# Issuing the interleaved step loop in program order on four engines with a manual schedule

A Trainium2 kernel in Tile, reviewed for correctness before it was run.

## The reference

~~~python
import numpy as np
import jax
import jax.numpy as jnp
def _softmax(x, axis=-1):
    return jax.nn.softmax(x, axis=axis)
def _gelu(x):
    return jax.nn.gelu(x, approximate=True)
def _silu(x):
    return jax.nn.silu(x)
def _sigmoid(x):
    return jax.nn.sigmoid(x)
def _layernorm(x, axis=-1, eps=1e-05):
    m = jnp.mean(x, axis=axis, keepdims=True)
    v = jnp.var(x, axis=axis, keepdims=True)
    return (x - m) / jnp.sqrt(v + eps)
def _scatter_add(tgt, idx, src, axis=0):
    return tgt.at[idx].add(src)
def _segment_sum(src, seg, n):
    return jax.ops.segment_sum(src, seg, n)
kernel_name = 'mk_adaln_d1_jaxref_r8_81eb31'
def setup_inputs(seed: int=0):
    np.random.seed(seed)
    _w = jnp.asarray
    def _L0_attn_setup():
        import jax, jax.numpy as jnp
        import numpy as np
        NUM_HEADS = 4
        CHUNK = 64
        GATE_NORM = 16.0
        EPS = 1e-05
        def _xavier(key, fan_in, fan_out):
            gain = 2.0 ** (-2.5)
            limit = gain * np.sqrt(6.0 / (fan_in + fan_out))
            return jax.random.uniform(key, (fan_in, fan_out), jnp.float32, -limit, limit)
        def _to_chunks(t, B, H, NC, C):
            d = t.shape[-1]
            return t.reshape(B, H, NC, C, d).transpose(2, 0, 1, 3, 4)
        def _gla_forward(x, Wq, Wk, Wv, Wg, gk_w1, gk_w2, gk_b2, g_norm_w, Wo):
            B, L, D = x.shape
            H = NUM_HEADS
            C = CHUNK
            NC = L // C
            q = x @ Wq
            k = x @ Wk
            v = x @ Wv
            gk = jax.nn.log_sigmoid(x @ gk_w1 @ gk_w2 + gk_b2) / GATE_NORM
            def split_heads(t):
                return t.reshape(B, L, H, -1).transpose(0, 2, 1, 3)
            q, k, v, gk = map(split_heads, (q, k, v, gk))
            dk = q.shape[-1]
            scale = dk ** (-0.5)
            qc = _to_chunks(q, B, H, NC, C)
            kc = _to_chunks(k, B, H, NC, C)
            vc = _to_chunks(v, B, H, NC, C)
            gc = _to_chunks(gk, B, H, NC, C)
            Bcum = jnp.cumsum(gc, axis=3)
            causal = jnp.tril(jnp.ones((C, C), jnp.float32))
            def step(Hst, inp):
                qi, ki, vi, bi = inp
                qg = qi * jnp.exp(bi) * scale
                kg = ki * jnp.exp(-bi)
                o_inter = jnp.einsum('bhcd,bhde->bhce', qg, Hst)
                A = jnp.einsum('bhtd,bhsd->bhts', qg, kg) * causal
                o_intra = jnp.einsum('bhts,bhse->bhte', A, vi)
                b_last = bi[:, :, -1:, :]
                kH = ki * jnp.exp(b_last - bi)
                H_new = jnp.exp(b_last).transpose(0, 1, 3, 2) * Hst + jnp.einsum('bhcd,bhce->bhde', kH, vi)
                return (H_new, o_inter + o_intra)
            dv = v.shape[-1]
            H0 = jnp.zeros((B, H, dk, dv), jnp.float32)
            _, oc = jax.lax.scan(step, H0, (qc, kc, vc, Bcum))
            o = oc.transpose(1, 2, 0, 3, 4).reshape(B, H, L, dv)
            o = o.transpose(0, 2, 1, 3)
            rms = jnp.sqrt(jnp.mean(o * o, axis=-1, keepdims=True) + EPS)
            o_n = o / rms * g_norm_w
            g = (x @ Wg).reshape(B, L, H, dv)
            o = o_n * g * jax.nn.sigmoid(g)
            return o.reshape(B, L, H * dv) @ Wo
        key = jax.random.key(seed)
        ks = jax.random.split(key, 8)
        B, L, D = (4, 256, 128)
        Dk, Dv, R = (128, 256, 16)
        x = jax.random.normal(ks[0], (B, L, D), jnp.float32)
        return {'x': x, 'Wq': _xavier(ks[1], D, Dk), 'Wk': _xavier(ks[2], D, Dk), 'Wv': _xavier(ks[3], D, Dv), 'Wg': _xavier(ks[4], D, Dv), 'gk_w1': _xavier(ks[5], D, R), 'gk_w2': _xavier(ks[6], R, Dk), 'gk_b2': jnp.zeros((Dk,), jnp.float32), 'g_norm_w': jnp.ones((Dv // NUM_HEADS,), jnp.float32), 'Wo': _xavier(ks[7], Dv, D)}
    _L0_attn_in = _L0_attn_setup()
    def _L0_ffn_setup():
        import jax, jax.numpy as jnp
        import numpy as np
        D_MODEL = 128
        N_HEADS = 16
        HEAD_DIM = D_MODEL // N_HEADS
        KV_LATENT = 64
        N_EXPERTS = 4
        D_HIDDEN = 4 * D_MODEL
        B, T = (2, 128)
        def rmsnorm(x, w, eps=1e-06):
            return w * (x * jax.lax.rsqrt(jnp.mean(x * x, axis=-1, keepdims=True) + eps))
        def layernorm(x, g, b, eps=1e-05):
            mu = jnp.mean(x, axis=-1, keepdims=True)
            var = jnp.mean((x - mu) ** 2, axis=-1, keepdims=True)
            return (x - mu) * jax.lax.rsqrt(var + eps) * g + b
        def apply_rope(x):
            t, d = (x.shape[2], x.shape[3])
            half = d // 2
            pos = jnp.arange(t, dtype=x.dtype)[:, None]
            inv_freq = 1.0 / 10000.0 ** (jnp.arange(half, dtype=x.dtype) / half)
            ang = pos * inv_freq[None, :]
            sin, cos = (jnp.sin(ang), jnp.cos(ang))
            x1, x2 = (x[..., :half], x[..., half:])
            return jnp.concatenate([x1 * cos - x2 * sin, x1 * sin + x2 * cos], axis=-1)
        def mla_attention(x, Wq, Wdkv, Wuk, Wuv, Wo, ln_g, ln_b):
            b, t, _ = x.shape
            q = (x @ Wq.T).reshape(b, t, N_HEADS, HEAD_DIM).transpose(0, 2, 1, 3)
            latent = layernorm(x @ Wdkv.T, ln_g, ln_b)
            k = (latent @ Wuk.T).reshape(b, t, N_HEADS, HEAD_DIM).transpose(0, 2, 1, 3)
            v = (latent @ Wuv.T).reshape(b, t, N_HEADS, HEAD_DIM).transpose(0, 2, 1, 3)
            q = apply_rope(q)
            k = apply_rope(k)
            scores = jnp.einsum('bhqd,bhkd->bhqk', q, k) / np.sqrt(HEAD_DIM)
            causal = jnp.tril(jnp.ones((t, t), dtype=bool))
            scores = jnp.where(causal, scores, -jnp.inf)
            attn = jax.nn.softmax(scores, axis=-1)
            out = jnp.einsum('bhqk,bhkd->bhqd', attn, v).transpose(0, 2, 1, 3).reshape(b, t, D_MODEL)
            return out @ Wo.T
        def moe(x, gate_w, gate_b, W1, b1, W2, b2):
            logits = x @ gate_w.T + gate_b
            top = jnp.argmax(logits, axis=-1)
            onehot = jax.nn.one_hot(top, N_EXPERTS, dtype=x.dtype)
            h = jax.nn.relu(jnp.einsum('btd,ehd->bteh', x, W1) + b1)
            y = jnp.einsum('bteh,edh->bted', h, W2) + b2
            return jnp.einsum('bted,bte->btd', y, onehot)
        key = jax.random.key(seed)
        ks = jax.random.split(key, 16)
        s = lambda fan_in: 1.0 / np.sqrt(fan_in)
        return {'x': jax.random.normal(ks[0], (B, T, D_MODEL), jnp.float32), 'norm1_w': jnp.ones((D_MODEL,), jnp.float32), 'norm2_w': jnp.ones((D_MODEL,), jnp.float32), 'Wq': jax.random.normal(ks[1], (D_MODEL, D_MODEL), jnp.float32) * s(D_MODEL), 'Wdkv': jax.random.normal(ks[2], (KV_LATENT, D_MODEL), jnp.float32) * s(D_MODEL), 'Wuk': jax.random.normal(ks[3], (D_MODEL, KV_LATENT), jnp.float32) * s(KV_LATENT), 'Wuv': jax.random.normal(ks[4], (D_MODEL, KV_LATENT), jnp.float32) * s(KV_LATENT), 'Wo': jax.random.normal(ks[5], (D_MODEL, D_MODEL), jnp.float32) * s(D_MODEL), 'ln_g': jnp.ones((KV_LATENT,), jnp.float32), 'ln_b': jnp.zeros((KV_LATENT,), jnp.float32), 'gate_w': jax.random.normal(ks[6], (N_EXPERTS, D_MODEL), jnp.float32) * s(D_MODEL), 'gate_b': jnp.zeros((N_EXPERTS,), jnp.float32), 'W1': jax.random.normal(ks[7], (N_EXPERTS, D_HIDDEN, D_MODEL), jnp.float32) * s(D_MODEL), 'b1': jnp.zeros((N_EXPERTS, D_HIDDEN), jnp.float32), 'W2': jax.random.normal(ks[8], (N_EXPERTS, D_MODEL, D_HIDDEN), jnp.float32) * s(D_HIDDEN), 'b2': jnp.zeros((N_EXPERTS, D_MODEL), jnp.float32)}
    _L0_ffn_in = _L0_ffn_setup()
    _L0_c = _w((lambda *s: np.random.randn(*s).astype(np.float32) * 0.05)(32, 128))
    _L0_wmod = _w((lambda *s: np.random.randn(*s).astype(np.float32) * 0.05)(128, 6 * 128) * 128 ** (-0.5))
    _d = {'L0_attn_x': _L0_attn_in['x'], 'L0_attn_Wq': _L0_attn_in['Wq'], 'L0_attn_Wk': _L0_attn_in['Wk'], 'L0_attn_Wv': _L0_attn_in['Wv'], 'L0_attn_Wg': _L0_attn_in['Wg'], 'L0_attn_gk_w1': _L0_attn_in['gk_w1'], 'L0_attn_gk_w2': _L0_attn_in['gk_w2'], 'L0_attn_gk_b2': _L0_attn_in['gk_b2'], 'L0_attn_g_norm_w': _L0_attn_in['g_norm_w'], 'L0_attn_Wo': _L0_attn_in['Wo'], 'L0_ffn_norm1_w': _L0_ffn_in['norm1_w'], 'L0_ffn_norm2_w': _L0_ffn_in['norm2_w'], 'L0_ffn_Wq': _L0_ffn_in['Wq'], 'L0_ffn_Wdkv': _L0_ffn_in['Wdkv'], 'L0_ffn_Wuk': _L0_ffn_in['Wuk'], 'L0_ffn_Wuv': _L0_ffn_in['Wuv'], 'L0_ffn_Wo': _L0_ffn_in['Wo'], 'L0_ffn_ln_g': _L0_ffn_in['ln_g'], 'L0_ffn_ln_b': _L0_ffn_in['ln_b'], 'L0_ffn_gate_w': _L0_ffn_in['gate_w'], 'L0_ffn_gate_b': _L0_ffn_in['gate_b'], 'L0_ffn_W1': _L0_ffn_in['W1'], 'L0_ffn_b1': _L0_ffn_in['b1'], 'L0_ffn_W2': _L0_ffn_in['W2'], 'L0_ffn_b2': _L0_ffn_in['b2'], 'L0_c': _L0_c, 'L0_wmod': _L0_wmod}
    _x0 = _d['L0_attn_x']
    _d['L0_attn_x'] = jax.random.normal(jax.random.fold_in(jax.random.key(seed), 1), (32, 256, 128), dtype=_x0.dtype)
    del _x0
    return _d
def reference(L0_attn_x, L0_attn_Wq, L0_attn_Wk, L0_attn_Wv, L0_attn_Wg, L0_attn_gk_w1, L0_attn_gk_w2, L0_attn_gk_b2, L0_attn_g_norm_w, L0_attn_Wo, L0_ffn_norm1_w, L0_ffn_norm2_w, L0_ffn_Wq, L0_ffn_Wdkv, L0_ffn_Wuk, L0_ffn_Wuv, L0_ffn_Wo, L0_ffn_ln_g, L0_ffn_ln_b, L0_ffn_gate_w, L0_ffn_gate_b, L0_ffn_W1, L0_ffn_b1, L0_ffn_W2, L0_ffn_b2, L0_c, L0_wmod):
    def _L0_attn_ref(x, Wq, Wk, Wv, Wg, gk_w1, gk_w2, gk_b2, g_norm_w, Wo):
        import jax, jax.numpy as jnp
        import numpy as np
        NUM_HEADS = 4
        CHUNK = 64
        GATE_NORM = 16.0
        EPS = 1e-05
        def _xavier(key, fan_in, fan_out):
            gain = 2.0 ** (-2.5)
            limit = gain * np.sqrt(6.0 / (fan_in + fan_out))
            return jax.random.uniform(key, (fan_in, fan_out), jnp.float32, -limit, limit)
        def _to_chunks(t, B, H, NC, C):
            d = t.shape[-1]
            return t.reshape(B, H, NC, C, d).transpose(2, 0, 1, 3, 4)
        def _gla_forward(x, Wq, Wk, Wv, Wg, gk_w1, gk_w2, gk_b2, g_norm_w, Wo):
            B, L, D = x.shape
            H = NUM_HEADS
            C = CHUNK
            NC = L // C
            q = x @ Wq
            k = x @ Wk
            v = x @ Wv
            gk = jax.nn.log_sigmoid(x @ gk_w1 @ gk_w2 + gk_b2) / GATE_NORM
            def split_heads(t):
                return t.reshape(B, L, H, -1).transpose(0, 2, 1, 3)
            q, k, v, gk = map(split_heads, (q, k, v, gk))
            dk = q.shape[-1]
            scale = dk ** (-0.5)
            qc = _to_chunks(q, B, H, NC, C)
            kc = _to_chunks(k, B, H, NC, C)
            vc = _to_chunks(v, B, H, NC, C)
            gc = _to_chunks(gk, B, H, NC, C)
            Bcum = jnp.cumsum(gc, axis=3)
            causal = jnp.tril(jnp.ones((C, C), jnp.float32))
            def step(Hst, inp):
                qi, ki, vi, bi = inp
                qg = qi * jnp.exp(bi) * scale
                kg = ki * jnp.exp(-bi)
                o_inter = jnp.einsum('bhcd,bhde->bhce', qg, Hst)
                A = jnp.einsum('bhtd,bhsd->bhts', qg, kg) * causal
                o_intra = jnp.einsum('bhts,bhse->bhte', A, vi)
                b_last = bi[:, :, -1:, :]
                kH = ki * jnp.exp(b_last - bi)
                H_new = jnp.exp(b_last).transpose(0, 1, 3, 2) * Hst + jnp.einsum('bhcd,bhce->bhde', kH, vi)
                return (H_new, o_inter + o_intra)
            dv = v.shape[-1]
            H0 = jnp.zeros((B, H, dk, dv), jnp.float32)
            _, oc = jax.lax.scan(step, H0, (qc, kc, vc, Bcum))
            o = oc.transpose(1, 2, 0, 3, 4).reshape(B, H, L, dv)
            o = o.transpose(0, 2, 1, 3)
            rms = jnp.sqrt(jnp.mean(o * o, axis=-1, keepdims=True) + EPS)
            o_n = o / rms * g_norm_w
            g = (x @ Wg).reshape(B, L, H, dv)
            o = o_n * g * jax.nn.sigmoid(g)
            return o.reshape(B, L, H * dv) @ Wo
        return _gla_forward(x, Wq, Wk, Wv, Wg, gk_w1, gk_w2, gk_b2, g_norm_w, Wo)
    def _L0_ffn_ref(x, norm1_w, norm2_w, Wq, Wdkv, Wuk, Wuv, Wo, ln_g, ln_b, gate_w, gate_b, W1, b1, W2, b2):
        import jax, jax.numpy as jnp
        import numpy as np
        D_MODEL = 128
        N_HEADS = 16
        HEAD_DIM = D_MODEL // N_HEADS
        KV_LATENT = 64
        N_EXPERTS = 4
        D_HIDDEN = 4 * D_MODEL
        B, T = (2, 128)
        def rmsnorm(x, w, eps=1e-06):
            return w * (x * jax.lax.rsqrt(jnp.mean(x * x, axis=-1, keepdims=True) + eps))
        def layernorm(x, g, b, eps=1e-05):
            mu = jnp.mean(x, axis=-1, keepdims=True)
            var = jnp.mean((x - mu) ** 2, axis=-1, keepdims=True)
            return (x - mu) * jax.lax.rsqrt(var + eps) * g + b
        def apply_rope(x):
            t, d = (x.shape[2], x.shape[3])
            half = d // 2
            pos = jnp.arange(t, dtype=x.dtype)[:, None]
            inv_freq = 1.0 / 10000.0 ** (jnp.arange(half, dtype=x.dtype) / half)
            ang = pos * inv_freq[None, :]
            sin, cos = (jnp.sin(ang), jnp.cos(ang))
            x1, x2 = (x[..., :half], x[..., half:])
            return jnp.concatenate([x1 * cos - x2 * sin, x1 * sin + x2 * cos], axis=-1)
        def mla_attention(x, Wq, Wdkv, Wuk, Wuv, Wo, ln_g, ln_b):
            b, t, _ = x.shape
            q = (x @ Wq.T).reshape(b, t, N_HEADS, HEAD_DIM).transpose(0, 2, 1, 3)
            latent = layernorm(x @ Wdkv.T, ln_g, ln_b)
            k = (latent @ Wuk.T).reshape(b, t, N_HEADS, HEAD_DIM).transpose(0, 2, 1, 3)
            v = (latent @ Wuv.T).reshape(b, t, N_HEADS, HEAD_DIM).transpose(0, 2, 1, 3)
            q = apply_rope(q)
            k = apply_rope(k)
            scores = jnp.einsum('bhqd,bhkd->bhqk', q, k) / np.sqrt(HEAD_DIM)
            causal = jnp.tril(jnp.ones((t, t), dtype=bool))
            scores = jnp.where(causal, scores, -jnp.inf)
            attn = jax.nn.softmax(scores, axis=-1)
            out = jnp.einsum('bhqk,bhkd->bhqd', attn, v).transpose(0, 2, 1, 3).reshape(b, t, D_MODEL)
            return out @ Wo.T
        def moe(x, gate_w, gate_b, W1, b1, W2, b2):
            logits = x @ gate_w.T + gate_b
            top = jnp.argmax(logits, axis=-1)
            onehot = jax.nn.one_hot(top, N_EXPERTS, dtype=x.dtype)
            h = jax.nn.relu(jnp.einsum('btd,ehd->bteh', x, W1) + b1)
            y = jnp.einsum('bteh,edh->bted', h, W2) + b2
            return jnp.einsum('bted,bte->btd', y, onehot)
        x = x + mla_attention(rmsnorm(x, norm1_w), Wq, Wdkv, Wuk, Wuv, Wo, ln_g, ln_b)
        x = x + moe(rmsnorm(x, norm2_w), gate_w, gate_b, W1, b1, W2, b2)
        return x
    x = L0_attn_x
    mod = (_silu(L0_c) @ L0_wmod).reshape(L0_c.shape[0], 6, 1, -1)
    sa, ca, ga, sb, cb, gb = (mod[:, 0], mod[:, 1], mod[:, 2], mod[:, 3], mod[:, 4], mod[:, 5])
    ga = (2 * (ga >= 0) - 1) * jnp.maximum(jnp.abs(ga), 0.25)
    gb = (2 * (gb >= 0) - 1) * jnp.maximum(jnp.abs(gb), 0.25)
    h = _layernorm(x, axis=-1) * (1 + ca) + sa
    x = x + ga * _L0_attn_ref(h, L0_attn_Wq, L0_attn_Wk, L0_attn_Wv, L0_attn_Wg, L0_attn_gk_w1, L0_attn_gk_w2, L0_attn_gk_b2, L0_attn_g_norm_w, L0_attn_Wo)
    h = _layernorm(x, axis=-1) * (1 + cb) + sb
    x = x + gb * _L0_ffn_ref(h, L0_ffn_norm1_w, L0_ffn_norm2_w, L0_ffn_Wq, L0_ffn_Wdkv, L0_ffn_Wuk, L0_ffn_Wuv, L0_ffn_Wo, L0_ffn_ln_g, L0_ffn_ln_b, L0_ffn_gate_w, L0_ffn_gate_b, L0_ffn_W1, L0_ffn_b1, L0_ffn_W2, L0_ffn_b2)
    return x
_drawn_inputs = setup_inputs
def setup_inputs(seed=0):
    import zlib
    import numpy as np
    out = dict(_drawn_inputs(seed))
    spreads = {'L0_attn_gk_b2': (0.0, 0.8),
     'L0_attn_g_norm_w': (1.0, 0.6),
     'L0_ffn_norm1_w': (1.0, 0.2),
     'L0_ffn_norm2_w': (1.0, 0.2),
     'L0_ffn_ln_g': (1.0, 0.2),
     'L0_ffn_ln_b': (0.0, 0.1),
     'L0_ffn_gate_b': (0.0, 0.1),
     'L0_ffn_b1': (0.0, 0.487),
     'L0_ffn_b2': (0.0, 0.351)}
    factors = {'L0_attn_Wq': 6.52,
     'L0_attn_Wk': 6.079,
     'L0_attn_Wv': 6.638,
     'L0_attn_Wg': 5.908,
     'L0_attn_gk_w1': 8.0,
     'L0_attn_gk_w2': 8.0,
     'L0_attn_Wo': 5.605}
    for name, (base, spread) in spreads.items():
        noise = np.random.default_rng([zlib.crc32(name.encode()), seed]).standard_normal(out[name].shape)
        drawn = base * np.exp(spread * noise) if base else spread * noise
        out[name] = jnp.asarray(drawn.astype(out[name].dtype))
    for name, factor in factors.items():
        out[name] = (out[name] * factor).astype(out[name].dtype)
    return out
~~~

## The kernel before

This version passed the check below.

Parts that the change does not touch are left out, as marked.

~~~python
from contextlib import ExitStack
import concourse.bass as bass
import concourse.tile as tile
from concourse import mybir
from concourse._compat import with_exitstack
F32 = mybir.dt.float32
BF16 = mybir.dt.bfloat16
U32 = mybir.dt.uint32
AF = mybir.ActivationFunctionType
ALU = mybir.AluOpType
AX = mybir.AxisListType
PSUM = bass.MemoryType.PSUM
P = 128
L = 256
GH, GDK, GDV = 4, 32, 64
CH = 64
MID = 64
AH, AD = 16, 8
NE, FF = 4, 512
FC = FF // P
LAT = 64
NEG = -(2.0 ** 120)
T = 2 * L
NT = T // P
N_PARTS = {"gla": 17, "front": 8, "core": 17, "route": 5, "finish": 2}
GROUPS = (4, 4, 4, 3, 1)
GT = max(GROUPS) * NT
NBLK = max(GROUPS) * NT + NE - 1
WROW = FF + FC * P + FC + P
# ... lines 30 to 35 left out
def adaln_block(ctx: ExitStack, tc: tile.TileContext, d, out):
    nc = tc.nc
    x_d = d["x"]
    B = x_d.shape[0]
    NSTEP = B // 2
    const = ctx.enter_context(tc.tile_pool(name="const", bufs=1))
    dram = ctx.enter_context(tc.tile_pool(name="dram", bufs=1, space=bass.MemoryType.DRAM))
    nc.scalar.preload_act_table_set("natural_log_exp_and_others")
    def load(name, shape, eng):
        t = const.tile(list(shape), F32, tag="w_" + name, name="w_" + name)
        eng.dma_start(t, d[name])
        return t
    cs = const.tile([P, 1028], F32, name="w_consts")
# ... lines 49 to 55 left out
    cmask = const.tile([P, P], F32, name="cmask")
    su16 = const.tile([P, P], F32, name="su16")
    lu16 = const.tile([P, P], F32, name="lu16")
    first = const.tile([P, 1], F32, name="first")
    nc.gpsimd.memset(first[0:MID, :], 1.0 / 16.0)
    nc.gpsimd.memset(first[MID:P, :], 0.0)
    nc.vector.tensor_scalar(su16, tri, 0.0, None, ALU.is_ge)
    nc.vector.tensor_sub(su16, su16, ident)
    nc.vector.tensor_scalar(cmask, su16, -1.0, 1.0, ALU.mult, ALU.add)
    nc.vector.tensor_scalar(su16, su16, 1.0 / 16.0, None, ALU.mult)
    nc.vector.tensor_scalar(lu16, cmask, 1.0 / 16.0, first, ALU.mult, ALU.subtract)
    cols = load("cols", [P, 21], nc.scalar)
# ... lines 68 to 70 left out
    ):
        t = const.tile([P, n], F32, name=name)
# ... lines 73 to 89 left out
    f_wo = const.tile([P, 2, P], F32, name="f_wo")
# ... lines 91 to 99 left out
    gbb = const.tile([P, NE], F32, name="gbb")
    nc.scalar.dma_start(gbb, d["gb"].partition_broadcast(P))
    eps5 = const.tile([P, 1], F32, name="eps5")
    nc.gpsimd.memset(eps5, 1e-5)
    eps6 = const.tile([P, 1], F32, name="eps6")
    nc.gpsimd.memset(eps6, 1e-6)
    one = const.tile([P, 1], F32, name="one")
    nc.gpsimd.memset(one, 1.0)
    ones3 = const.tile([3, P], BF16, name="ones3")
    nc.gpsimd.memset(ones3, 1.0)
    gkb3 = const.tile([3, P], BF16, name="gkb3")
    rest = const.tile([1, P], F32, name="rest")
    nc.vector.tensor_copy(rest, gkb)
    for k in range(3):
        part = const.tile([1, P], BF16, name=f"part{k}")
        nc.vector.tensor_copy(part, rest)
        nc.vector.tensor_sub(rest, rest, part)
        nc.sync.dma_start(gkb3[k : k + 1, :], part)
    pri = const.tile([P, NE], F32, name="pri")
    for e in range(NE):
        nc.gpsimd.memset(pri[:, e : e + 1], float(NE - e))
    before = const.tile([P, P], BF16, name="before")
    nc.gpsimd.memset(before, 1.0)
    nc.gpsimd.affine_select(before, before, [[1, P]], ALU.is_gt, 0.0, base=0, channel_multiplier=-1)
    onesb = const.tile([P, P], BF16, name="onesb")
    nc.gpsimd.memset(onesb, 1.0)
    none = const.tile([P, NE], F32, name="none")
    nc.gpsimd.memset(none, 0.0)
    zrow = const.tile([NBLK, P], F32, name="zrow")
    nc.gpsimd.memset(zrow, 0.0)
    identb = const.tile([P, P], BF16, name="identb")
    nc.vector.tensor_copy(identb, ident)
    mask = const.tile([P, P], BF16, name="mask")
    nc.vector.tensor_copy(mask, tri)
    maskT = const.tile([P, P], BF16, name="maskT")
    nc.gpsimd.memset(maskT, 0.0)
    nc.gpsimd.affine_select(maskT, maskT, [[1, P]], ALU.is_ge, NEG, base=0, channel_multiplier=-1)
    selc = const.tile([P, 4], F32, name="selc")
# ... lines 138 to 140 left out
    sel = const.tile([P, 4, P], BF16, name="sel")
    nc.vector.tensor_copy(sel, bc(selc, 2, P))
    nmx = [const.tile([P, 2, 4, 32], BF16, name=f"nmx{b}") for b in range(2)]
# ... lines 144 to 146 left out
    for k in range(2):
        vm = const.tile([P, NT, AH, 32], F32, name=f"vm{k}")
# ... lines 149 to 159 left out
    saT = const.tile([P, B], F32, name="saT")
    caT = const.tile([P, B], F32, name="caT")
    w12 = const.tile([P, P], F32, name="w12")
    mod_d = dram.tile([B, 4 * P], F32, name="mod_d")
    with tc.tile_pool(name="setup", bufs=1) as setup, tc.tile_pool(
        name="setup_ps", bufs=1, space=PSUM
    ) as setup_ps:
        def temp(name, shape):
            return setup.tile(list(shape), F32, tag=name, name=name)
# ... lines 169 to 172 left out
        w12_ps = setup_ps.tile([P, P], F32, name="w12_ps")
# ... lines 174 to 180 left out
        modT_ps = setup_ps.tile([P, 2 * B], F32, name="modT_ps")
# ... lines 182 to 186 left out
        nc.vector.tensor_copy(saT, modT_ps[:, 0:B])
        nc.vector.tensor_scalar(caT, modT_ps[:, B : 2 * B], 1.0, None, ALU.add)
        mod_ps = setup_ps.tile([B, 4 * P], F32, name="mod_ps")
        nc.tensor.matmul(mod_ps, lhsT=scT, rhs=wmod[:, 2 * P : 6 * P], start=True, stop=True)
        mrow = temp("mrow", [B, 4, P])
        for j in (0, 3):
# ... lines 193 to 196 left out
            nc.vector.tensor_scalar(sg, m, 0.0, 2.0, ALU.is_ge, ALU.mult)
            nc.vector.tensor_scalar(sg, sg, -1.0, None, ALU.add)
            nc.vector.scalar_tensor_tensor(mrow[:, j, :], mag, 0.25, sg, ALU.max, ALU.mult)
        nc.vector.tensor_copy(mrow[:, 1, :], mod_ps[:, P : 2 * P])
        nc.vector.tensor_scalar(mrow[:, 2, :], mod_ps[:, 2 * P : 3 * P], 1.0, None, ALU.add)
        nc.sync.dma_start(mod_d, mrow.rearrange("b k f -> b (k f)"))
    wtab = dram.tile([P * NE, WROW], F32, name="wtab")
# ... lines 204 to 210 left out
    io = ctx.enter_context(tc.tile_pool(name="io", bufs=2))
    wk = ctx.enter_context(tc.tile_pool(name="wk", bufs=1))
    pp = ctx.enter_context(tc.tile_pool(name="pp", bufs=5))
    ex = ctx.enter_context(tc.tile_pool(name="ex", bufs=3))
    st = ctx.enter_context(tc.tile_pool(name="st", bufs=4))
    ps_sc = ctx.enter_context(tc.tile_pool(name="ps_sc", bufs=1, space=PSUM))
    ps_ge = ctx.enter_context(tc.tile_pool(name="ps_ge", bufs=4, space=PSUM))
    def ps(name):
        return ps_ge.tile([P, 512], F32, tag="ps", name=name)
    def sc(name):
        return ps_sc.tile([P, 4, 512], F32, tag="sc", name=name)
    def rsqrt(v, n, eps, scale, name):
        r = st.tile([P, n], F32, tag=f"r{n}", name=name)
# ... lines 224 to 226 left out
    def normalise(dst, src, name):
        s6 = st.tile([P, NT, 6], F32, tag="s6", name=f"s6{name}")
        mv = st.tile([P, NT, 2], F32, tag="mv", name=f"mv{name}")
# ... lines 230 to 238 left out
    def rms_normalise(dst, src, name):
        sq = wk.tile([P, NT, P], F32, tag="sq", name=f"sq{name}")
        nc.scalar.activation(sq, src, AF.Square)
        ss = st.tile([P, NT], F32, tag="ss", name=f"ss{name}")
        nc.vector.tensor_reduce(ss, sq, AX.X, ALU.add)
        r = rsqrt(ss, NT, eps6, 1.0 / P, f"rr{name}")
        for i in range(NT):
            nc.vector.tensor_scalar(dst[:, i, :], src[:, i, :], r[:, i : i + 1], None, ALU.mult)
    def transposed(src, name, width=P):
        pt = ps(f"tp{name}")
# ... lines 249 to 252 left out
    def fetch(s):
        xt = io.tile([P, NT, P], F32, tag="x", name=f"x{s}")
# ... lines 255 to 259 left out
    def fetch_mod(s, name, k, n):
        mod = io.tile([P, 2, n, P], F32, tag=f"mod_{name}", name=f"mod_{name}{s}")
# ... lines 262 to 266 left out
    def gla(s):
        xt = state[s]["x"]
        ga = fetch_mod(s, "a", 0, 1)
        xh = wk.tile([P, NT, P], F32, tag="xn", name=f"xh{s}", bufs=2)
# ... lines 271 to 273 left out
        hT = wk.tile([P, T], F32, tag="hT", name=f"hT{s}")
# ... lines 275 to 288 left out
        ls = wk.tile([P, 512], F32, tag="ls", name=f"ls{s}")
        log_sigmoid(ls, z)
        yield
        sig = wk.tile([P, 2, 512], F32, tag="sig", name=f"sig{s}")
# ... lines 293 to 304 left out
        kv = wk.tile([P, NT, P + L], F32, tag="kv", name=f"kv{s}")
# ... lines 306 to 331 left out
        kh = wk.tile([P, 2, P], F32, tag="kh", name=f"kh{s}")
        nc.scalar.activation(kh.rearrange("p b f -> p (b f)"), rev[:, 0:L], AF.Exp)
        ed = st.tile([P, 2], F32, tag="ed", name=f"ed{s}")
# ... lines 335 to 338 left out
        eb = wk.tile([P, T], F32, tag="eb", name=f"eb{s}")
        nc.scalar.activation(eb, bT, AF.Exp)
        kg = wk.tile([P, T], F32, tag="kg", name=f"kg{s}")
# ... lines 342 to 347 left out
        qg = wk.tile([P, T], F32, tag="qg", name=f"qg{s}")
# ... lines 349 to 352 left out
        hst = wk.tile([P, 2, L], F32, tag="hst", name=f"hst{s}")
# ... lines 354 to 363 left out
        am = wk.tile([P, GH, NT, P], F32, tag="am", name=f"am{s}")
# ... lines 365 to 378 left out
        ss = st.tile([P, 16], F32, tag="oss", name=f"oss{s}")
        op = []
        for b in range(2):
# ... lines 382 to 395 left out
            osq = wk.tile([P, 512], F32, tag="sq", name=f"osq{s}_{b}")
# ... lines 397 to 403 left out
        osb = wk.tile([P, 2, 512], F32, tag="osb", name=f"osb{s}")
# ... lines 405 to 412 left out
        oT = wk.tile([P, 2, 2, L], F32, tag="oT", name=f"oT{s}")
# ... lines 414 to 432 left out
        x1 = wk.tile([P, NT, P], F32, tag="x1", name=f"x1{s}", bufs=3)
# ... lines 434 to 441 left out
    def front(s):
        x1 = state[s]["x1"]
        mod = fetch_mod(s, "b", 1, 2)
        h2 = wk.tile([P, NT, P], F32, tag="h2", name=f"h2{s}", bufs=2)
# ... lines 446 to 450 left out
        xn = wk.tile([P, NT, P], F32, tag="xn", name=f"xn{s}", bufs=2)
# ... lines 452 to 454 left out
        xnT = wk.tile([P, T], F32, tag="xnT", name=f"xnT{s}")
        nc.scalar.activation(xnT, pt, AF.Copy, scale=n1w)
        yield
        def rotary(w, rhs, name, dst):
            parts = []
            for j, tab in enumerate((cos, sin)):
                r_ps = ps(f"{name}{j}")
                nc.tensor.matmul(r_ps, lhsT=w[:, j, :], rhs=rhs, start=True, stop=True)
                t = wk.tile([P, 2, L], F32, tag=f"rot{j}", name=f"rot{name}{j}")
# ... lines 464 to 472 left out
        lat = wk.tile([P, NT, LAT], F32, tag="lat", name=f"latn{s}")
        normalise(lat, l_ps[:, 0 : NT * LAT].rearrange("p (i f) -> p i f", i=NT), f"l{s}")
        yield
        qm = wk.tile([P, 4, T], F32, tag="qm", name=f"qm{s}", bufs=2)
        rotary(f_wq, xnT, f"q{s}_", qm[:, 3, :])
        for j in range(4):
            nc.vector.tensor_scalar(qm[:, j, :], qm[:, 3, :], jm[:, j : j + 1], None, ALU.mult)
        yield
        pt = transposed(lat, f"l{s}", LAT)
        latT = wk.tile([LAT, T], F32, tag="latT", name=f"latT{s}")
        nc.vector.tensor_scalar(latT, pt[0:LAT, :], lng, lnb, ALU.mult, ALU.add)
        yield
        kT = wk.tile([P, T], F32, tag="akT", name=f"akT{s}", bufs=2)
# ... lines 486 to 494 left out
    def core(s):
        h2, qm, kT = (state[s][k] for k in ("h2", "qm", "kT"))
        vm = vms[s % 2][0]
        attT = wk.tile([P, 2, T], F32, tag="attT", name=f"attT{s}")
# ... lines 499 to 520 left out
        def turned_maxima(b):
# ... lines 522 to 524 left out
            t_ps = ps_ge.tile([P, 1024], BF16, tag="ps", name=f"nt{s}_{b}")
# ... lines 526 to 529 left out
            nmT = wk.tile([P, L], BF16, tag="nmT", name=f"nmT{s}_{b}", bufs=2)
            nc.vector.tensor_copy(nmT, t_ps[:, 0:L])
            return nmT
        def probabilities(b, nmT, kb, j0):
            per, q0 = (2, 0) if kb == 0 else (4, P)
            t0, nq = b * L, L - q0
            banks = sc(f"t{s}_{b}{kb}{j0}")
# ... lines 537 to 556 left out
            pT = pp.tile([P, 4, 512], F32, tag="pT", name=f"pT{s}_{b}{kb}{j0}", bufs=3)
            nc.scalar.activation(pT, banks, AF.Exp, scale=AD ** -0.5)
            return pT
        def values(b, h, o, pair, later):
            for kb in range(2):
                for i in range(2):
                    for g in range(4):
                        hd = 4 * g + 2 * h + i
                        if kb == 0:
                            rhs, q0 = pair[:, g, i * L : (i + 1) * L], 0
                        else:
                            rhs, q0 = later[:, g, (2 * h + i) * P : (2 * h + i + 1) * P], P
                        nc.tensor.matmul(
# ... lines 570 to 574 left out
        def divided(b, o):
            sums = wk.tile([P, 512], F32, tag="sums", name=f"sums{s}_{b}")
# ... lines 577 to 583 left out
        nm = [
            st.tile([P, 2, 4, 4], F32, tag=f"nm{b}", name=f"nm{s}_{b}", bufs=2) for b in range(2)
# ... lines 586 to 629 left out
        x3 = wk.tile([P, NT, P], F32, tag="x3", name=f"x3{s}", bufs=2)
# ... lines 631 to 636 left out
    def group_of(s):
        return next(g for g in groups if g["first"] <= s < g["first"] + g["n"])
    def gate(s):
        return fetch_mod(s, "g", 3, 1)[:, :, 0, :]
    def route(s):
# ... lines 642 to 644 left out
        if k == 0:
            g["oh"] = st.tile([P, n, NT + 1, NE], BF16, tag="oh", name=f"oh{s}", bufs=2)
            nc.gpsimd.memset(g["oh"], 0.0)
            g["slot"] = st.tile([P, n, NT], F32, tag="slot", name=f"slot{s}", bufs=2)
            g["count"] = none
            g["xs"] = dram.tile([n * T, P], F32, name=f"xs{s}")
            g["ys"] = dram.tile([g["nb"] * P, P], F32, name=f"ys{s}")
            g["perm"] = dram.tile([g["nb"] * P, 1], F32, name=f"perm{s}")
            nc.sync.dma_start(
                g["perm"].rearrange("(b p) o -> b (p o)", p=P), zrow[0 : g["nb"], :]
            )
        xn = wk.tile([P, NT, P], F32, tag="xm", name=f"xm{s}")
        rms_normalise(xn, x3, f"d{s}")
        nc.sync.dma_start(
            g["xs"][k * T : (k + 1) * T].rearrange("(i p) f -> p i f", p=P), xn
        )
        yield
        pt = transposed(xn, f"d{s}")
        xT = wk.tile([P, T], F32, tag="xmT", name=f"xmT{s}")
        nc.scalar.activation(xT, pt, AF.Copy, scale=n2w)
        base = wk.tile([P, NT, P], F32, tag="base", name=f"base{s}")
        gb = gate(s)
        nc.gpsimd.tensor_mul(
            base.rearrange("p (b i) f -> p b i f", b=2),
            x3.rearrange("p (b i) f -> p b i f", b=2), bc(gb, 2, 2),
        )
        nc.gpsimd.tensor_add(base, base, x1)
        kept = dram.tile([P, NT * P], F32, name=f"kept{s}")
        nc.sync.dma_start(kept, base.rearrange("p i f -> p (i f)"))
        yield
        g_ps = ps(f"gate{s}")
        for i in range(NT):
            nc.tensor.matmul(
                g_ps[:, i * NE : (i + 1) * NE], lhsT=xT[:, i * P : (i + 1) * P], rhs=gw,
                start=True, stop=True,
            )
        lg = st.tile([P, NT, NE], F32, tag="lg", name=f"lg{s}")
        nc.vector.tensor_add(
            lg, g_ps[:, 0 : NT * NE].rearrange("p (i e) -> p i e", i=NT), bc(gbb, 1, NT)
        )
        mx = st.tile([P, NT], F32, tag="mx", name=f"mx{s}")
        nc.vector.tensor_reduce(mx, lg, AX.X, ALU.max)
        nc.vector.tensor_tensor(lg, lg, bc(mx, 2, NE), ALU.is_equal)
        nc.vector.tensor_mul(lg, lg, bc(pri, 1, NT))
        nc.vector.tensor_reduce(mx, lg, AX.X, ALU.max)
        oh = g["oh"][:, k]
        nc.vector.tensor_tensor(oh[:, 0:NT], lg, bc(mx, 2, NE), ALU.is_equal)
        yield
        r_ps = ps(f"rank{s}")[:, 0 : (NT + 1) * NE]
        nc.tensor.matmul(
            r_ps, lhsT=before, rhs=oh.rearrange("p i e -> p (i e)"), start=True, stop=False
        )
        for i in range(NT):
            nc.tensor.matmul(
                r_ps[:, (i + 1) * NE :], lhsT=onesb, rhs=bc(oh[:, i], 1, NT - i),
                start=False, stop=(i == NT - 1),
            )
        rank = st.tile([P, NT + 1, NE], F32, tag="rank", name=f"rank{s}")
        nc.vector.tensor_add(
            rank, r_ps.rearrange("p (i e) -> p i e", e=NE), bc(g["count"], 1, NT + 1)
        )
        g["count"] = rank[:, NT]
        mine = st.tile([P, NT, NE], F32, tag="mine", name=f"mine{s}")
        nc.vector.tensor_mul(mine, rank[:, 0:NT], oh[:, 0:NT])
        nc.vector.tensor_reduce(g["slot"][:, k], mine, AX.X, ALU.add)
        del state[s]
        state[s] = {"kept": kept}
    def tables(g):
        n, nb = g["n"], g["nb"]
        s, nj = g["first"], g["n"] * NT
        def temp(name, shape, dt=F32, bufs=1):
            return st.tile(list(shape), dt, tag=f"t_{name}", name=f"{name}{s}", bufs=bufs)
        over = temp("over", [P, NE, GT])[:, :, 0:nj]
        nc.vector.tensor_tensor(over, bc(g["count"], 2, nj), bc(jrow[:, 0:nj], 1, NE), ALU.is_gt)
        blocks = temp("blocks", [P, NE])
        nc.vector.tensor_reduce(blocks, over, AX.X, ALU.add)
        end = temp("end", [P, NE])
        nc.gpsimd.memset(end[:, 0:1], 0.0)
        for e in range(NE - 1):
            nc.vector.tensor_add(end[:, e + 1 : e + 2], end[:, e : e + 1], blocks[:, e : e + 1])
        shift = temp("shift", [P, NE])
        nc.vector.tensor_scalar(shift, end, float(P), None, ALU.mult)
        moved = temp("moved", [P, GT, NE])[:, 0:nj].rearrange("p (k i) e -> p k i e", i=NT)
        for k in range(n):
            nc.vector.tensor_mul(moved[:, k], g["oh"][:, k, 0:NT], bc(shift, 1, NT))
        place = temp("place", [P, GT])[:, 0:nj].rearrange("p (k i) -> p k i", i=NT)
        nc.vector.tensor_reduce(place, moved, AX.X, ALU.add)
        yidx = temp("yidx", [P, GT], U32, 2)
        nc.vector.tensor_add(
            yidx[:, 0:nj].rearrange("p (k i) -> p k i", i=NT), place, g["slot"]
        )
        puts = []
        for i in range(nj):
            now = nc.gpsimd.indirect_dma_start(
                out=g["perm"][:], out_offset=bass.IndirectOffsetOnAxis(ap=yidx[:, i : i + 1], axis=0),
                in_=tok[:, i : i + 1], in_offset=None,
            )
            for was in puts:
                tc.declare_no_dep(now.ins, was.ins, reason="places differ")
            puts.append(now)
        ge = temp("ge", [P, NE - 1, NBLK])[:, :, 0:nb]
        nc.vector.tensor_tensor(ge, bc(blk[:, 0:nb], 1, NE - 1), bc(end[:, 1:NE], 2, nb), ALU.is_ge)
        expert = temp("expert", [P, NBLK])[:, 0:nb]
        nc.vector.tensor_reduce(expert, ge.rearrange("p e b -> p b e"), AX.X, ALU.add)
        widx = temp("widx", [P, NBLK], U32, 2)
        nc.vector.tensor_scalar(widx[:, 0:nb], expert, 1.0, pcol, ALU.mult, ALU.add)
        prow = temp("prow", [NBLK, P])
        nc.sync.dma_start(prow[0:nb, :], g["perm"].rearrange("(b p) o -> b (p o)", p=P))
        pt = ps(f"perm{s}")
        nc.tensor.transpose(pt[:, 0:nb], prow[0:nb, :], ident[0:nb, 0:nb])
        xidx = temp("xidx", [P, NBLK], U32, 2)
        nc.vector.tensor_copy(xidx[:, 0:nb], pt[:, 0:nb])
        g.update(widx=widx, xidx=xidx, yidx=yidx)
    def gather(g, b):
        s = g["first"]
        w = ex.tile([P, WROW], F32, tag="w", name=f"w{s}_{b}")
        nc.gpsimd.indirect_dma_start(
            out=w, out_offset=None, in_=wtab[:],
            in_offset=bass.IndirectOffsetOnAxis(ap=g["widx"][:, b : b + 1], axis=0),
        )
        x = ex.tile([P, P], F32, tag="x", name=f"xb{s}_{b}")
        nc.gpsimd.indirect_dma_start(
            out=x, out_offset=None, in_=g["xs"][:],
            in_offset=bass.IndirectOffsetOnAxis(ap=g["xidx"][:, b : b + 1], axis=0),
        )
        return w, x
    def experts(g):
        s, nb = g["first"], g["nb"]
        tables(g)
        yield
        yield
        ahead = [gather(g, 0)]
        yield
        yield
        for b in range(nb):
            w, x = ahead.pop(0)
            if b + 1 < nb:
                ahead.append(gather(g, b + 1))
            pt = ps(f"xt{s}_{b}")
            nc.tensor.transpose(pt[:, 0:P], x, ident)
            xT = ex.tile([P, P], F32, tag="xT", name=f"xT{s}_{b}")
            nc.vector.tensor_scalar(xT, pt[:, 0:P], n2w, None, ALU.mult)
            h_ps = ps(f"h{s}_{b}")
            for c in range(FC):
                nc.tensor.matmul(
                    h_ps[:, c * P : (c + 1) * P], lhsT=w[:, c * P : (c + 1) * P], rhs=xT,
                    start=True, stop=True,
                )
            yield
            ht = ex.tile([P, FC, P], F32, tag="ht", name=f"ht{s}_{b}", bufs=2)
            for c in range(FC):
                bias = w[:, FF + FC * P + c : FF + FC * P + c + 1]
                h = h_ps[:, c * P : (c + 1) * P]
                if c % 2:
                    nc.scalar.activation(ht[:, c], h, AF.Relu, bias=bias)
                else:
                    nc.vector.tensor_scalar(ht[:, c], h, bias, 0.0, ALU.add, ALU.max)
            y_ps = ps(f"y{s}_{b}")
            for c in range(FC):
                nc.tensor.matmul(
                    y_ps[:, 0:P], lhsT=ht[:, c], rhs=w[:, FF + c * P : FF + (c + 1) * P],
                    start=(c == 0), stop=(c == FC - 1),
                )
            y = ex.tile([P, P], F32, tag="y", name=f"y{s}_{b}")
            nc.vector.tensor_add(y, y_ps[:, 0:P], w[:, WROW - P :])
            nc.sync.dma_start(g["ys"][b * P : (b + 1) * P, :], y)
            yield
    def finish(s):
        g = group_of(s)
        gb = gate(s)
        base = io.tile([P, NT, P], F32, tag="back", name=f"back{s}", bufs=1)
        nc.sync.dma_start(base.rearrange("p i f -> p (i f)"), state[s]["kept"])
        res = io.tile([P, NT, P], F32, tag="res", name=f"res{s}")
        for i in range(NT):
            at = g["yidx"][:, (s - g["first"]) * NT + i :][:, 0:1]
            nc.gpsimd.indirect_dma_start(
                out=res[:, i, :], out_offset=None, in_=g["ys"][:],
                in_offset=bass.IndirectOffsetOnAxis(ap=at, axis=0),
            )
        yield
        resv = res.rearrange("p (b i) f -> p b i f", b=2)
        nc.gpsimd.tensor_mul(resv, resv, bc(gb, 2, 2))
        nc.gpsimd.tensor_add(res, res, base)
        nc.sync.dma_start(
            out[2 * s : 2 * s + 2].rearrange("b (i p) f -> p b i f", p=P), resv
        )
        del state[s]
    order = []
    for s in range(NSTEP):
        order.append((s - 3.0, fetch, s, None))
        for part, start, span in (
            (gla, s - 2.3, 1.0), (front, s - 1.15, 1.0), (core, float(s), 1.0),
            (route, s + 1.05, 0.5),
        ):
            n, run = N_PARTS[part.__name__], part(s)
            order += [(start + i * span / n, part, s, run) for i in range(n)]
    for g in groups:
        last = g["first"] + g["n"] - 1
        start, span = last + 1.7, 2.5 if last < NSTEP - 2 else 1.0
        n, run = 2 * g["nb"] + 5, experts(g)
        order += [(start + i * span / n, experts, g["first"], run) for i in range(n)]
        for k in range(g["n"]):
            s, run = g["first"] + k, finish(g["first"] + k)
            at = start + span + 0.2 * k
            order += [(at, finish, s, run), (at + 0.3, finish, s, run)]
    order.sort(key=lambda x: x[0])
    for _, part, s, run in order:
        if run is None:
            part(s)
        else:
            next(run, None)
def _constants():
    import numpy as np
    a = np.arange(P)
    same = (a[:, None] // CH) == (a[None, :] // CH)
    upto = same & (a[:, None] <= a[None, :])
    after = same & (a[:, None] > a[None, :])
    bd = (a[:, None] // GDK) == (np.arange(L)[None, :] // GDV)
    tri = np.where(a[None, :] <= a[:, None], 0.0, NEG)
    half = AD // 2
    freq = (1.0 / np.float32(10000.0) ** (np.arange(half, dtype=np.float32) / np.float32(half)))
    ang = np.arange(L, dtype=np.float32)[None, :] * freq.astype(np.float32)[a % half][:, None]
    cos, sin = np.cos(ang.astype(np.float64)), np.sin(ang.astype(np.float64))
    sin = np.where((a % AD < half)[:, None], -sin, sin)
    sc = AD ** -0.5
    jm = (a[:, None] // AD) % 4 == np.arange(4)[None, :]
    parts = [np.eye(P), upto / 16.0, after / 16.0, upto, bd, tri, cos * sc, sin * sc, cos, sin, jm]
    return np.ascontiguousarray(np.concatenate(parts, axis=1).astype(np.float32))
def kernel(**inputs):
    import numpy as np
    import concourse.bacc as bacc
    from concourse.bass_utils import run_bass_kernel_spmd as run
    w = {k[3:]: np.asarray(v) for k, v in inputs.items()}
    swap = np.arange(P).reshape(AH, 2, AD // 2)[:, ::-1].reshape(P)
    def col(v):
        c = np.zeros((P, 1), v.dtype)
        c[: v.size, 0] = v
        return c
    wq, wk = w["ffn_Wq"], w["ffn_Wuk"]
    arrays = {
        "x": w["attn_x"],
        "cT": w["c"].T,
        "wmod": w["wmod"],
        "consts": _constants(),
        "cols": np.concatenate(
            [
                col(np.concatenate([w["attn_g_norm_w"]] * 2)), col(w["ffn_norm1_w"]),
                col(w["ffn_norm2_w"]), col(w["ffn_ln_g"]), col(w["ffn_ln_b"]),
                w["ffn_b1"].reshape(NE * FF // P, P).T,
            ],
            axis=1,
        ),
        "a_wq": w["attn_Wq"],
        "a_wkv": np.concatenate([w["attn_Wk"], w["attn_Wv"]], axis=1),
        "a_wg": w["attn_Wg"],
        "gk1T": w["attn_gk_w1"].T,
        "gk2": w["attn_gk_w2"],
        "gkb": w["attn_gk_b2"][None, :],
        "a_wo": w["attn_Wo"].reshape(2, P, P).transpose(1, 0, 2),
        "f_wq": np.stack([wq.T, wq[swap].T], axis=1),
        "f_wd": w["ffn_Wdkv"].T,
        "f_wk": np.stack([wk.T, wk[swap].T], axis=1),
        "f_wv": w["ffn_Wuv"].T,
        "f_wo": w["ffn_Wo"].T,
        "gw": w["ffn_gate_w"].T,
        "gb": w["ffn_gate_b"],
        "b2": w["ffn_b2"],
        "w1": w["ffn_W1"].transpose(2, 0, 1),
        "w2": w["ffn_W2"].reshape(NE, P, FF // P, P).transpose(3, 0, 2, 1),
    }
    arrays = {f"in_{k}": np.ascontiguousarray(v) for k, v in arrays.items()}
    nc = bacc.Bacc("TRN2", target_bir_lowering=False, num_devices=1)
    aps = {
        k[3:]: nc.dram_tensor(k, v.shape, mybir.dt.from_np(v.dtype), kind="ExternalInput").ap()
        for k, v in arrays.items()
    }
    shape = w["attn_x"].shape
    out = nc.dram_tensor("out_0", shape, F32, kind="ExternalOutput").ap()
    with tile.TileContext(nc) as tc:
        adaln_block(tc, aps, out)
    r = run(nc, [arrays], core_ids=[0])
    return r.results[0]["out_0"]
~~~

## The change

The kernel already sorts its fetches and the parts of all its generators (gla, front, core, route, experts, finish) by a hand-chosen time. The change wraps the loop that runs them in `tc.manual_schedule` for PE, DVE, Activation and SP. Those four engines then issue their instructions in that hand-made order instead of the order the scheduler's heap would pick. Pool stays with the scheduler, so gathers and Pool arithmetic can still fill gaps.

~~~diff
--- before.py
+++ after.py
@@ -847,13 +847,14 @@
             s, run = g["first"] + k, finish(g["first"] + k)
             at = start + span + 0.2 * k
             order += [(at, finish, s, run), (at + 0.3, finish, s, run)]
     order.sort(key=lambda x: x[0])
-    for _, part, s, run in order:
-        if run is None:
-            part(s)
-        else:
-            next(run, None)
+    with tc.manual_schedule(engines={mybir.EngineType.PE, mybir.EngineType.DVE, mybir.EngineType.Activation, mybir.EngineType.SP}):
+        for _, part, s, run in order:
+            if run is None:
+                part(s)
+            else:
+                next(run, None)
 def _constants():
     import numpy as np
     a = np.arange(P)
     same = (a[:, None] // CH) == (a[None, :] // CH)
~~~

## The check

The check is the build for the chip, then a run in the instruction-level simulator with its race detector on. The run must end, and the outputs must be finite and agree with the reference within bounds. The ways it can end:

A. it passes
B. a data race: two accesses to the same memory (SBUF, PSUM or DRAM) that nothing orders, a PSUM bank conflict among them
C. a semaphore race: a wait that different increments can meet, or an increment or clear that is not ordered with a wait and can change what the wait sees
D. deadlock or hang: instructions wait on each other for ever, whether the build finds the cycle, the simulator stops, or the run times out
E. NaN or inf turns up in an output or on the way
F. wrong values: finite, but they differ from the reference by more than the check allows
G. a read of memory that was never written or still holds another tile's data, or an access out of bounds
H. the build refuses the kernel: no space, an operand or instruction that the hardware rules do not allow, or a check of the builder such as low-precision accumulation
I. the chip stops the program with an error

## The review, before the run

No arithmetic, shape, index or dtype changes. Tile still tracks dependencies and generates the semaphores, so races and wrong values are remote. What changes is freedom of order. Before, an instruction whose tile had no free slot could wait while later work on the same engine ran and freed one. Now, on four engines, such an instruction holds back everything behind it. The test for each tag is whether, in the sorted order, the last reader of tile k comes before the first write of tile k+bufs. If not, and no other slot of the tag is free by then, that reader must be reachable without the blocked engine.

**Checked and safe**
- `x` (2 slots): written at s-3, needed until gla ends at s-1.36. x(s+2) is written at s-1.
- `x1` (3 slots): written by the end of gla, last read by `nc.gpsimd.tensor_add(base, base, x1)` in route at about s+1.15. x1(s+3) comes near s+1.64.
- `qm`, `akT` (2 slots): the next writer of a slot is in the later parts of front(s+2), after core(s) ends at s+0.94.
- `x3` (2 slots): read by route at s+1.05 to s+1.15, long before x3(s+2).
- `mod_g` (2 slots): with finish at 7.2, 7.4, 7.6, 7.8 and second halves 0.3 later, each tile is consumed before its slot is wanted.
- `back` (`bufs=1`): finish(1) loads it at 7.4, before finish(0) reads it at 7.5. SP waits, but the reader is on Pool, which is not in the set. Its inputs were all issued earlier, so this stalls and resolves.
- `oh`, `slot`, `yidx`, `widx`, `xidx` (2 slots per group): a slot's previous group is finished in time, even for the short last groups. `rank` (4 slots) also holds until `tables`.
- `w` and the gathered `x` in `ex` (3 slots): at most two are live, and Pool writes them.

**Least trusted place: `h2`, with `bufs=2`**
- Front allocates it near its start, and `normalise` is most likely its first writer. `normalise` also takes a PSUM source (`l_ps`), so it runs on DVE or ACT. Both engines are now in order.
- Core fetches `h2` from `state[s]`. The reference adds attention to that value, so its use must be the residual sum into `x3`, which core allocates at its very end. That sum reads a matmul result in PSUM, so Pool cannot do it.

With `(front, s - 1.15, 1.0)` and `(core, float(s), 1.0)`, the numbers for s=0 are:
- h2(0) is written at -1.15 and h2(1) at -0.15, so both slots are taken.
- h2(2) is written by front(2) part 0 at 2-1.15 = 0.85.
- core(0) parts 14, 15 and 16 stand at 0.824, 0.882 and 0.941.

`x3` of step 0 belongs to the last segment. Even if core has one segment fewer than its 17 positions (route shows four segments for five), it lands at 0.882, after 0.85. DVE then reaches the first write of h2(2) and waits for h2(0). The release of h2(0) waits for the `x3` add, which sits behind it on the same queue. If `normalise` writes on ACT, the remaining core work probably still needs ACT. The free scheduler stepped past this; a fixed order cannot. The left-out lines could rescue it only if core finishes within 15 segments or `h2` is first written a part later.

**Second suspect: the `ps` tag, 4 slots**
`h_ps` in experts stays live over a `yield`. The `o` accumulator in core and the `op` list in gla (two tiles) probably do too. If all of these were live at once, that would make four live tiles, with front or route then asking for a fifth on PE. The readers that would free one lie later in the order. `pT` with `bufs=3` has the same tightness inside core.

A deadlock over slots shows up while the kernel is built, before any value exists.

A 0.19, B 0.01, C 0.01, D 0.74, E 0.005, F 0.01, G 0.01, H 0.02, I 0.005.

Forecast: D

## The result

The version deadlocked.

~~~text
DeadlockException: Deadlock detected!
Tile end4_7401 (needed by I-7402, InstMemset from kernel.py::722) is waiting for a slot of tag 't_end' of pool 'st' (bufs=1); all of that tag's slots are held by end0_3984.
Tile oh8_7725 (needed by I-7726, InstMemset from kernel.py::647) is waiting for a slot of tag 'oh' of pool 'st' (bufs=2); all of that tag's slots are held by oh0_1486, oh4_4308.
Tile h22_1369 (needed by I-1383, InstTensorScalarPtr from kernel.py::236) is waiting for a slot of tag 'h2' of pool 'wk' (bufs=2); all of that tag's slots are held by h20_497, h21_782.
If the tiles on a line above must be live at the same time, raise bufs= for their tag or give some of them another tag.
  line 924, in kernel: with tile.TileContext(nc) as tc:
~~~

## Why

The cause is the new `with tc.manual_schedule(engines={...})` around the issue loop, together with `h2` having `bufs=2` and the start times `(front, s - 1.15, 1.0), (core, float(s), 1.0)`.

**Which wait is the root.** The message lists three waits. `h22_1369` is waiting to be written by an `InstTensorScalarPtr` at line 236, inside `normalise`. That function also takes a PSUM source, which Pool cannot read, and the instruction is not an activation, so the engine is taken to be DVE. Both DVE and Activation are in the fixed-order set. The other two waiters come from `nc.gpsimd.memset`, and Pool was left to the scheduler.

**Code order for `h2`.** The name is `f"h2{s}"`, so the waiter belongs to step 2 and the holders to steps 0 and 1.
- h2 of steps 0 and 1 is allocated by front at -1.15 and -0.15, which uses both slots.
- h2 of step 2 is allocated by front(2) position 0 at 2 - 1.15 = 0.85.
- core(0) position i stands at i/17. Position 14 is at 0.824, 15 at 0.882 and 16 at 0.941.

Core unpacks `h2` from `state[s]`. The reference adds attention to that value, and `x3` is allocated in core's last lines. The last access of step 0's `h2` is therefore inferred to fall in core's final segment, which sorts after 0.85 unless core has fewer than 16 segments.

So the waiter comes first in code order and the holder's last accessor later. DVE stops at I-1383. The accessor that would release `h20` is behind it in DVE's own order, or depends on DVE work that is. Before the change, the scheduler could issue the rest of core(0) on DVE while front(2) lacked a slot, and that version passed.

**The two Pool lines follow from this.**
- `end4` is written in `tables` of the group starting at 4, at 8.7. Every reader of `end0` is an `nc.vector` instruction in `tables` of group 0, at 4.7.
- `oh8` is written in route(8) at 9.05. The last readers of `oh0` are the `moved` products, also at 4.7.

In both, the holder's last reader comes before the waiter, so order alone makes no cycle. Those readers sit behind the stalled DVE. Pool kept going, because these memsets need no input, until it ran out of slots. The tile numbers rise in the same order as the times: h20 497, h21 782, h22 1369, oh0 1486, end0 3984, oh4 4308, end4 7401, oh8 7725.

**Repair (none is shown; both not run).**
- Give `h2` `bufs=3`. Step s then wants its slot at s - 1.15, while step s-3's core ended by s - 2.05. One `[P, NT, P]` fp32 slot costs 2 KiB per partition. Whether that fits is not shown.
- Or start front at `s - 1.05`. front(2) position 0 moves to 0.95, after core(0)'s last position at 0.941, and front still ends before core(s) begins. This needs no space.

By this count either removes the `h2` cycle rather than hiding it. Raising `bufs` of `t_end` or `oh` would not, since DVE would still be stuck.

**Not settled.** The lines that read `h2` in core are left out. Whether that read is on DVE or on an engine waiting for DVE is inferred. Whether another tag deadlocks after this point, for instance `ps` once experts run from 4.7, is not shown. Whether dropping only DVE from the set would do is also not shown.

## On a chip

The cycle is found while the kernel is built, so no program comes out to run on a chip. If this order were issued anyway, the Vector engine would wait for ever: the Trainium skill, page "PSUM — Partial Sum Buffer", states that its queue is strictly first-in, first-out, so nothing behind the blocked write could run.

## The review in hindsight

The review forecast D and named the tag that stalled. The deciding step was "h2(2) is written by front(2) part 0 at 2-1.15 = 0.85", set against core(0) positions at 0.882 and 0.941. The test it set for a tag was whether the last reader of tile k sorts before the first write of tile k+bufs. The message names the same steps: 2 waiting, 0 and 1 holding.

It left open whether `normalise` writes on DVE or ACT. The printed `InstTensorScalarPtr` rules out an activation.

Its line that for `oh` "a slot's previous group is finished in time" holds for the sorted order, and the `oh8` wait does not contradict it. That wait is Pool running ahead of a stalled DVE. The review never examined `t_end` with `bufs=1`, although the same count (4.7 against 8.7) clears it, and it did not say that free Pool memsets would appear as extra waiters.

The second suspect, `ps`, is not among the waits. That clears it only up to the stall.

## What to carry to other kernels

When a change fixes the issue order of an engine, check each tag in that order: the last access of tile k must come before the first write of tile k+bufs, or be reachable without the blocked engine, unless another slot of the tag is free by then. Slot counts that passed under a free scheduler do not settle this, because the scheduler could run the releasing work first. In a deadlock report with several waits, place each waiter and its holder's last reader in code order. Look first at a wait whose release comes later than the waiter; the others may only be a free engine that ran ahead.
